# GRU plus gated feed-forward kernel: order of the TensorE work items and of ScalarE's hidden-tile work inside each recurrence step

A Trainium2 kernel in raw Bass, reviewed for correctness before it was run.

## The reference

~~~python
import numpy as np
import jax
import jax.numpy as jnp
def _softmax(x, axis=-1):
    return jax.nn.softmax(x, axis=axis)
def _gelu(x):
    return jax.nn.gelu(x, approximate=True)
def _silu(x):
    return jax.nn.silu(x)
def _sigmoid(x):
    return jax.nn.sigmoid(x)
def _layernorm(x, axis=-1, eps=1e-05):
    m = jnp.mean(x, axis=axis, keepdims=True)
    v = jnp.var(x, axis=axis, keepdims=True)
    return (x - m) / jnp.sqrt(v + eps)
def _scatter_add(tgt, idx, src, axis=0):
    return tgt.at[idx].add(src)
def _segment_sum(src, seg, n):
    return jax.ops.segment_sum(src, seg, n)
kernel_name = 'mk_adaln_ffn_d1_seqx_r8_eb8bde'
def setup_inputs(seed: int=0):
    np.random.seed(seed)
    _w = jnp.asarray
    def _rec_inputs():
        import jax
        import jax.numpy as jnp
        _rk = jax.random.key(seed)
        x = -1.394e-06 + 0.9999 * jax.random.normal(jax.random.fold_in(_rk, 1), (128, 32, 256), jnp.float32)
        _lenS = 32 - jax.random.randint(jax.random.fold_in(_rk, 7), (128,), 0, max(1, 32 // 4) + 1, jnp.int32)
        _lenS2 = 32 - jax.random.randint(jax.random.fold_in(_rk, 8), (128,), 0, max(1, 32 // 4) + 1, jnp.int32)
        cond_2048 = -0.00499425 + 1.0058 * jax.random.normal(jax.random.fold_in(_rk, 11), (128, 256), jnp.float32)
        return (x, cond_2048)
    x, cond_2048 = _rec_inputs()
    def _L0_cond_setup():
        import jax, jax.numpy as jnp
        import numpy as np
        B, T, D = (16, 128, 256)
        key = jax.random.key(seed)
        k0, k1, k2, k3 = jax.random.split(key, 4)
        scale = 1.0 / np.sqrt(D)
        return {'initial_state': jax.random.normal(k0, (B, D), jnp.float32), 'inputs': jax.random.normal(k1, (B, T, D), jnp.float32), 'W_ih': jax.random.normal(k2, (D, 3 * D), jnp.float32) * scale, 'W_hh': jax.random.normal(k3, (D, 3 * D), jnp.float32) * scale, 'b_ih': jnp.zeros((3 * D,), jnp.float32), 'b_hh': jnp.zeros((3 * D,), jnp.float32)}
    _L0_cond_all = _L0_cond_setup()
    _L0_cond_in = {k: v for k, v in _L0_cond_all.items() if k in ('W_ih', 'W_hh', 'b_ih', 'b_hh')}
    del _L0_cond_all
    def _L0_ffn_setup():
        import jax, jax.numpy as jnp
        import numpy as np
        GROUP_SIZE = 64
        def ternary_quant(w_fp32, g=GROUP_SIZE):
            w = w_fp32.astype(jnp.bfloat16)
            w_g = w.reshape(-1, g)
            scale = jnp.clip(jnp.mean(jnp.abs(w_g), axis=-1, keepdims=True), 1e-08, None)
            q = jnp.clip(jnp.round(w_g / scale), -1, 1)
            w_hat = (q * scale).reshape(w.shape)
            return w + jax.lax.stop_gradient(w_hat - w)
        def rms_norm(x):
            eps = jnp.finfo(x.dtype).eps.astype(jnp.float32)
            xf = x.astype(jnp.float32)
            inv = jax.lax.rsqrt(jnp.mean(xf * xf, axis=-1, keepdims=True) + eps)
            return (xf * inv).astype(x.dtype)
        key = jax.random.key(seed)
        k1, k2, k3 = jax.random.split(key, 3)
        B, S, D = (2, 256, 256)
        H = 4 * D
        x = jax.random.normal(k1, (B, S, D), dtype=jnp.float32).astype(jnp.bfloat16)
        w_gate_up = jax.random.normal(k2, (2 * H, D), dtype=jnp.float32) * 0.02
        w_proj = jax.random.normal(k3, (D, H), dtype=jnp.float32) * 0.02
        return {'x': x, 'w_gate_up': w_gate_up, 'w_proj': w_proj}
    _L0_ffn_all = _L0_ffn_setup()
    _L0_ffn_in = {k: v for k, v in _L0_ffn_all.items() if k in ('w_gate_up', 'w_proj')}
    del _L0_ffn_all
    return {'x': x, 'cond_2048': cond_2048, 'L0_cond_W_ih': _L0_cond_in['W_ih'], 'L0_cond_W_hh': _L0_cond_in['W_hh'], 'L0_cond_b_ih': _L0_cond_in['b_ih'], 'L0_cond_b_hh': _L0_cond_in['b_hh'], 'L0_ffn_w_gate_up': _L0_ffn_in['w_gate_up'], 'L0_ffn_w_proj': _L0_ffn_in['w_proj']}
def reference(x, cond_2048, L0_cond_W_ih, L0_cond_W_hh, L0_cond_b_ih, L0_cond_b_hh, L0_ffn_w_gate_up, L0_ffn_w_proj):
    import jax
    import jax.numpy as jnp
    def _L0_cond_ref(initial_state, inputs, W_ih, W_hh, b_ih, b_hh):
        import jax, jax.numpy as jnp
        import numpy as np
        B, T, D = (16, 128, 256)
        def cell(h, x):
            gi = x @ W_ih + b_ih
            gh = h @ W_hh + b_hh
            i_r, i_z, i_n = jnp.split(gi, 3, axis=-1)
            h_r, h_z, h_n = jnp.split(gh, 3, axis=-1)
            r = jax.nn.sigmoid(i_r + h_r)
            z = jax.nn.sigmoid(i_z + h_z)
            n = jnp.tanh(i_n + r * h_n)
            h_new = (1.0 - z) * n + z * h
            return (h_new, h_new)
        xs = jnp.swapaxes(inputs, 0, 1)
        _, hs = jax.lax.scan(cell, initial_state, xs)
        return jnp.swapaxes(hs, 0, 1)
    def _L0_ffn_ref(x, w_gate_up, w_proj):
        import jax, jax.numpy as jnp
        import numpy as np
        GROUP_SIZE = 64
        def ternary_quant(w_fp32, g=GROUP_SIZE):
            w = w_fp32.astype(jnp.bfloat16)
            w_g = w.reshape(-1, g)
            scale = jnp.clip(jnp.mean(jnp.abs(w_g), axis=-1, keepdims=True), 1e-08, None)
            q = jnp.clip(jnp.round(w_g / scale), -1, 1)
            w_hat = (q * scale).reshape(w.shape)
            return w + jax.lax.stop_gradient(w_hat - w)
        def rms_norm(x):
            eps = jnp.finfo(x.dtype).eps.astype(jnp.float32)
            xf = x.astype(jnp.float32)
            inv = jax.lax.rsqrt(jnp.mean(xf * xf, axis=-1, keepdims=True) + eps)
            return (xf * inv).astype(x.dtype)
        wq_gu = ternary_quant(w_gate_up)
        gu = jnp.einsum('bsd,hd->bsh', x, wq_gu)
        gate, up = jnp.split(gu, 2, axis=-1)
        h = jax.nn.silu(gate) * up
        hn = rms_norm(h)
        wq_p = ternary_quant(w_proj)
        return jnp.einsum('bsh,dh->bsd', hn, wq_p)
    x = x + _L0_ffn_ref(_L0_cond_ref(cond_2048, x, L0_cond_W_ih, L0_cond_W_hh, L0_cond_b_ih, L0_cond_b_hh), L0_ffn_w_gate_up, L0_ffn_w_proj)
    return x
_drawn_inputs = setup_inputs
def setup_inputs(seed=0):
    import zlib
    import numpy as np
    out = dict(_drawn_inputs(seed))
    spreads = {'L0_cond_b_ih': (0.0, 0.1), 'L0_cond_b_hh': (0.0, 0.1)}
    factors = {}
    for name, (base, spread) in spreads.items():
        noise = np.random.default_rng([zlib.crc32(name.encode()), seed]).standard_normal(out[name].shape)
        drawn = base * np.exp(spread * noise) if base else spread * noise
        out[name] = jnp.asarray(drawn.astype(out[name].dtype))
    for name, factor in factors.items():
        out[name] = (out[name] * factor).astype(out[name].dtype)
    return out
~~~

## The kernel before

This version passed the check below.

~~~python
from contextlib import ExitStack
import concourse.bass as bass
from concourse import mybir
ALU = mybir.AluOpType
ACT = mybir.ActivationFunctionType
F32 = mybir.dt.float32
F32R = mybir.dt.float32r
BF16 = mybir.dt.bfloat16
P = 128
KD = 2
GS = 4
QG = 64
EPS = 2.0 ** -23
RING = 4
PE_BEFORE = [["C6", "G0", "in", "C7", "S"], ["G2", "U2", "in", "D0"],
             ["G4", "U4", "in", "D2"], ["G6", "U6", "in", "G7", "U7"]]
PE_AFTER = [["U0", "n", "G1", "U1"], ["n", "G3", "U3", "D1"], ["n", "G5", "U5", "D3"], ["n", "D4", "D5"]]
PE_ALONE = ["G0", "C6", "U0", "C7", "S", "G1", "U1", "G2", "U2", "D0", "G3", "U3", "D1", "G4", "U4", "D2",
            "G5", "U5", "D3", "G6", "U6", "D4", "G7", "U7", "D5", "D6", "D7", "T"]
def f32(ap):
    return ap.bitcast(F32)
def gru_ffn(nc, x, x_t, cond, cond_t, w_ih, w_hh, b_ih, b_hh, w_gate_up_t, w_proj_t, out):
    B, T, D = x.shape
    H = w_proj_t.shape[0]
    HT = H // P
    NG = T // GS
    G3 = 3 * D
    assert B == P and D == KD * P and HT == 8 and w_gate_up_t.shape[1] == 2 * H and GS == 4
    with ExitStack() as ctx:
        def sb(name, shape, dt=F32):
            return ctx.enter_context(nc.sbuf_tensor(name, shape, dt))
        def psum(name, shape):
            return ctx.enter_context(nc.psum_tensor(name, shape, F32))
        def sem(name):
            return ctx.enter_context(nc.semaphore(name))
        ps_rz = psum("ps_rz", [P, 512])
        ps_n = psum("ps_n", [P, 512])
        ps_gate = psum("ps_gate", [P, 2, 512])
        ps_up = psum("ps_up", [P, 512])
        ps_out = psum("ps_out", [P, GS, D])
        ps_hT = psum("ps_hT", [P, KD, P])
        x_all = sb("x_all", [P, T, D])
        xT_all = sb("xT_all", [P, KD, T, P])
        cT = sb("cT", [P, KD, P])
        xT_hi = sb("xT_hi", [P, 2, KD, P], F32R)
        xT_lo = sb("xT_lo", [P, 2, KD, P], F32R)
        wi_hi = sb("wi_hi", [P, KD, G3], F32R)
        wi_lo = sb("wi_lo", [P, KD, G3], F32R)
        wh_hi = sb("wh_hi", [P, KD, G3], F32R)
        wh_lo = sb("wh_lo", [P, KD, G3], F32R)
        b_rz = sb("b_rz", [P, 2, 2 * D])
        bias = sb("bias", [P, 2, 512])
        zeros = sb("zeros", [P, 512], BF16)
        ident = sb("ident", [P, P])
        ones = sb("ones", [P, 1])
        table = sb("table", [P, 1])
        rz = sb("rz", [P, 2 * D])
        r_hn = sb("r_hn", [P, D])
        n_pre = sb("n_pre", [P, D])
        n_act = sb("n_act", [P, D])
        omz = sb("omz", [P, D])
        zh = sb("zh", [P, D])
        omz_n = sb("omz_n", [P, D])
        h_nat = sb("h_nat", [P, 2, D])
        new_hi = sb("new_hi", [P, KD, GS - 1, P], F32R)
        new_lo = sb("new_lo", [P, KD, GS - 1, P], F32R)
        grp_hi = sb("grp_hi", [P, KD, GS, P], F32R)
        grp_lo = sb("grp_lo", [P, KD, GS, P], F32R)
        wguT = sb("wguT", [P, KD, 2 * H], F32R)
        wpT = sb("wpT", [P, HT, D], F32R)
        q_abs = sb("q_abs", [P, 2, 512], BF16)
        q_sign = sb("q_sign", [P, 2, 512], BF16)
        q_mean = sb("q_mean", [P, 2, 512], BF16)
        q_scale = sb("q_scale", [P, 2, 512], BF16)
        q_keep = sb("q_keep", [P, 2, 512], BF16)
        q_sk = sb("q_sk", [P, 2, 512], BF16)
        q_ones = sb("q_ones", [P, P], BF16)
        work = sb("work", [P, 8, 512])
        sg, gsg, hid, hid_sq = (work[:, 2 * i:2 * i + 2, :] for i in range(4))
        hid_hi = sb("hid_hi", [P, RING, 512], F32R)
        hid_lo = sb("hid_lo", [P, RING, 512], F32R)
        sq_sum = sb("sq_sum", [P, 512])
        ms = sb("ms", [P, GS])
        inv = sb("inv", [P, GS])
        minus_half = sb("minus_half", [P, GS])
        o_st = sb("o_st", [P, GS, D])
        wi, wh = (work[:, 4 * i:4 * i + 3, :].rearrange("p j c -> p (j c)")
                  .rearrange("p (k n) -> p k n", k=KD) for i in range(2))
        raw = x_all[:].rearrange("p t d -> p (t d)")
        wgu = raw[:, 0:KD * 2 * H].rearrange("p (k n) -> p k n", k=KD)
        wpj = raw[:, KD * 2 * H:KD * 2 * H + HT * D].rearrange("p (j d) -> p j d", j=HT)
        q_diff, q_mag = (o_st[:, 2 * i:2 * i + 2, :].rearrange("p a c -> p (a c)").bitcast(BF16)
                         .rearrange("p (a c) -> p a c", a=2) for i in range(2))
        ld_x0, ld_x1, ld_xr, ld_x, ld_c, ld_cT, ld_wi, ld_wh, ld_b = (
            sem(n) for n in ("ld_x0", "ld_x1", "ld_xr", "ld_x", "ld_c", "ld_cT", "ld_wi", "ld_wh", "ld_b"))
        ld_w = [sem(f"ld_w{i}") for i in range(5)]
        zeroed, consts = sem("zeroed"), sem("consts")
        wi_hi_ok, wi_ok, wh_hi_ok, wh_ok = sem("wi_hi_ok"), sem("wi_ok"), sem("wh_hi_ok"), sem("wh_ok")
        bias_ok, opened = sem("bias_ok"), sem("opened")
        q_sum = sem("q_sum")
        q_abs_ok, q_sign_ok, q_mean_ok = sem("q_abs_ok"), sem("q_sign_ok"), sem("q_mean_ok")
        q_scale_ok, q_keep_ok, q_sk_ok, q_w_ok = (sem(n) for n in
                                                  ("q_scale_ok", "q_keep_ok", "q_sk_ok", "q_w_ok"))
        q_diff_ok, q_mag_ok = sem("q_diff_ok"), sem("q_mag_ok")
        rz_sum, n_sum, hT = sem("rz_sum"), sem("n_sum"), sem("hT")
        rz_ok, n_ok, h_hi, x_hi = (sem(n) for n in ("rz_ok", "n_ok", "h_hi", "x_hi"))
        rz_seed, n_seed = sem("rz_seed"), sem("n_seed")
        r_hn_ok, n_pre_ok, zh_ok, omz_n_ok, h_ok, h_lo, x_lo = (
            sem(n) for n in ("r_hn_ok", "n_pre_ok", "zh_ok", "omz_n_ok", "h_ok", "h_lo", "x_lo"))
        grp_hi_ok, grp_lo_ok = sem("grp_hi_ok"), sem("grp_lo_ok")
        gate, up = sem("gate"), sem("up")
        sg_ok, hid_hi_ok, hid_sq_ok = sem("sg_ok"), sem("hid_hi_ok"), sem("hid_sq_ok")
        gsg_ok, hid_ok, hid_lo_ok = sem("gsg_ok"), sem("hid_ok"), sem("hid_lo_ok")
        sq_added = sem("sq_added")
        down, sq_tok, ms_ok, inv_ok, o_ok, stored = (
            sem(n) for n in ("down", "sq_tok", "ms_ok", "inv_ok", "o_ok", "stored"))
        def up_bank(G, j):
            return ps_rz if isinstance(G, int) and G == NG - 1 and j % 2 else ps_up
        def state(hi_lo, s):
            new, grp = (new_hi, grp_hi) if hi_lo == "hi" else (new_lo, grp_lo)
            return new[:, :, s, :] if s < GS - 1 else grp[:, :, s, :]
        units = [("gu", k, r) for r in (0, HT) for k in range(KD)]
        units += [("gu", k, r) for r in (4, HT + 4) for k in range(KD)]
        units += [("pj", 0, j) for j in range(0, HT, 2)]
        NU = len(units)
        row_tiles = (0, HT, 4, HT + 4)
        prep_units = {0: [(2, 3), (4, 5), (6, 7), (8, 9)], 1: [(10, 11), (), (), ()]}
        FIRST_LATE = 10
        def q_sum_bank(u):
            i = 2 * (u % 2)
            return ps_out[:, i:i + 2, :].rearrange("p a d -> p (a d)")
        def unit_part(u, gate_up, proj):
            kind, k, r = units[u]
            if kind == "gu":
                return gate_up[:, k, r * P:(r + 4) * P]
            return proj[:, r:r + 2, :].rearrange("p j d -> p (j d)")
        block = ctx.enter_context(nc.Block())
        @block.sync
        def _(sp):
            gu = w_gate_up_t.rearrange("(k p) n -> p k n", p=P)
            xt = x_t.rearrange("(k p) t b -> p k t b", p=P)
            def load_gate_up(i):
                cols = slice(row_tiles[i] * P, (row_tiles[i] + 4) * P)
                sp.dma_start(wgu[:, :, cols], gu[:, :, cols]).then_inc(ld_w[i], 16)
            sp.dma_start(wi, w_ih.rearrange("(k p) n -> p k n", p=P)).then_inc(ld_wi, 16)
            sp.dma_start(xT_all[:, :, 0:2, :], xt[:, :, 0:2, :]).then_inc(ld_x0, 16)
            for i, b in enumerate((b_ih, b_hh)):
                row = b.rearrange("(o n) -> o n", o=1).to_broadcast([P, G3])
                sp.dma_start(b_rz[:, i, :], row[:, 0:2 * D]).then_inc(ld_b, 16)
                sp.dma_start(bias[:, 1, i * D:(i + 1) * D], row[:, 2 * D:G3]).then_inc(ld_b, 16)
            sp.dma_start(cT[:], cond_t.rearrange("(k p) b -> p k b", p=P)).then_inc(ld_cT, 16)
            sp.dma_start(wh, w_hh.rearrange("(k p) n -> p k n", p=P)).then_inc(ld_wh, 16)
            sp.dma_start(h_nat[:, 1, :], cond).then_inc(ld_c, 16)
            load_gate_up(0)
            sp.dma_start(xT_all[:, :, 2:2 * GS, :], xt[:, :, 2:2 * GS, :]).then_inc(ld_x1, 16)
            for i in range(1, 4):
                load_gate_up(i)
            sp.dma_start(wpj, w_proj_t.rearrange("(j p) d -> p j d", p=P)).then_inc(ld_w[4], 16)
            sp.dma_start(xT_all[:, :, 2 * GS:T, :], xt[:, :, 2 * GS:T, :]).then_inc(ld_xr, 16)
            sp.wait_ge(q_sign_ok, NU)
            sp.dma_start(x_all[:], x).then_inc(ld_x, 16)
            def store(G):
                sp.wait_ge(o_ok, G + 1)
                sp.dma_start(out[:, bass.ts(G, GS), :], o_st[:]).then_inc(stored, 16)
            with sp.Fori(0, NG) as G:
                store(G)
            sp.wait_ge(stored, 16 * NG)
        @block.gpsimd
        def _(pool):
            nc.gpsimd.memset(zeros[:], 0.0).then_inc(zeroed, 1)
            nc.gpsimd.memset(q_ones[:], 0.0).then_inc(zeroed, 1)
            nc.gpsimd.memset(ident[:], 0.0).then_inc(zeroed, 1)
            nc.gpsimd.memset(ones[:], 1.0).then_inc(consts, 1)
            nc.gpsimd.memset(minus_half[:], -0.5).then_inc(consts, 1)
            pool.wait_ge(zeroed, 3)
            nc.gpsimd.affine_select(out=ident[:], in_=ident[:], compare_op=ALU.not_equal, fill=1.0,
                                    base=0, pattern=[[-1, P]], channel_multiplier=1).then_inc(consts, 1)
            for h in range(P // QG):
                pool.wait_ge(consts, 3 + h)
                block_ones = q_ones[h * QG:(h + 1) * QG, h * QG:(h + 1) * QG]
                nc.gpsimd.memset(block_ones, 1.0).then_inc(consts, 1)
            pool.wait_ge(consts, 5)
            pool.wait_ge(ld_b, 64)
            nc.gpsimd.tensor_tensor(bias[:, 0, :], b_rz[:, 0, :], b_rz[:, 1, :],
                                    ALU.add).then_inc(bias_ok, 1)
            def straight_through(u):
                b = u % 2
                pool.wait_ge(q_scale_ok, u + 1)
                if u >= 2:
                    pool.wait_ge(q_w_ok, u - 1)
                nc.gpsimd.tensor_tensor(q_diff[:, b], q_scale[:, b], q_abs[:, b],
                                        ALU.subtract).then_inc(q_diff_ok, 1)
                pool.wait_ge(q_diff_ok, u + 1)
                nc.gpsimd.tensor_tensor(q_mag[:, b], q_abs[:, b], q_diff[:, b],
                                        ALU.add).then_inc(q_mag_ok, 1)
            for u in range(FIRST_LATE):
                straight_through(u)
            def tile(G, j):
                n = 8 * G + j
                pool.wait_ge(hid_hi_ok, n + 1)
                nc.gpsimd.tensor_tensor(hid_lo[:, j % RING], hid[:, j % 2], f32(hid_hi[:, j % RING]),
                                        ALU.subtract).then_inc(hid_lo_ok, 1)
                if j:
                    pool.wait_ge(hid_sq_ok, n + 1)
                    if j > 1:
                        pool.wait_ge(sq_added, 7 * G + j - 1)
                    nc.gpsimd.tensor_tensor(sq_sum[:], sq_sum[:], hid_sq[:, j % 2],
                                            ALU.add).then_inc(sq_added, 1)
            def finish(G):
                pool.wait_ge(ms_ok, G + 1)
                nc.gpsimd.tensor_tensor(inv[:], ms[:], minus_half[:], ALU.pow).then_inc(inv_ok, 1)
            def iteration(g, carry):
                if carry:
                    tile(g - 2, 7)
                    finish(g - 2)
                for j in range(HT - 1):
                    if isinstance(g, int) and g == 1 and j == 0:
                        straight_through(FIRST_LATE)
                    tile(g - 1, j)
                    if isinstance(g, int) and g == 1 and j == 0:
                        straight_through(FIRST_LATE + 1)
            iteration(1, False)
            with pool.Fori(2, NG) as g:
                iteration(g, True)
            iteration(NG, True)
            finish(NG - 1)
        @block.scalar
        def _(act):
            def rz_gates(t):
                act.wait_ge(rz_sum, t + 1)
                nc.scalar.activation(rz[:], ps_rz[:], ACT.Sigmoid).then_inc(rz_ok, 1)
            def seed_rz(t):
                if isinstance(t, int) and t == 0:
                    act.wait_ge(opened, 2)
                else:
                    act.wait_ge(rz_ok, t)
                nc.scalar.copy(ps_rz[:], bias[:, 0, :]).then_inc(rz_seed, 1)
            def seed_n(t):
                if not (isinstance(t, int) and t == 0):
                    act.wait_ge(n_pre_ok, t)
                nc.scalar.copy(ps_n[:], bias[:, 1, :]).then_inc(n_seed, 1)
            def n_gate(t):
                act.wait_ge(n_pre_ok, t + 1)
                nc.scalar.activation(n_act[:], n_pre[:], ACT.Tanh).then_inc(n_ok, 1)
            def state_hi(t, s):
                act.wait_ge(hT, t + 1)
                nc.scalar.copy(state("hi", s), ps_hT[:]).then_inc(h_hi, 1)
            def input_hi(t, b):
                nc.scalar.copy(xT_hi[:, b], xT_all[:, :, t, :]).then_inc(x_hi, 1)
            def silu_part(G, j):
                act.wait_ge(gate, 8 * G + j + 1)
                nc.scalar.activation(sg[:, j % 2], ps_gate[:, j % 2], ACT.Sigmoid).then_inc(sg_ok, 1)
            def hidden_parts(G, j):
                act.wait_ge(hid_ok, 8 * G + j + 1)
                nc.scalar.copy(hid_hi[:, j % RING], hid[:, j % 2]).then_inc(hid_hi_ok, 1)
                if j == 0:
                    if not (isinstance(G, int) and G == 0):
                        act.wait_ge(sq_tok, G)
                    nc.scalar.activation(sq_sum[:], hid[:, 0], ACT.Square).then_inc(hid_sq_ok, 1)
                    return
                if j >= 3:
                    act.wait_ge(sq_added, 7 * G + j - 2)
                elif not (isinstance(G, int) and G == 0):
                    act.wait_ge(sq_added, 7 * G)
                nc.scalar.activation(hid_sq[:, j % 2], hid[:, j % 2], ACT.Square).then_inc(hid_sq_ok, 1)
            def q_abs_of(u):
                b = u % 2
                kind, _, r = units[u]
                act.wait_ge(ld_w[row_tiles.index(r) if kind == "gu" else 4], 16)
                if u >= 2:
                    act.wait_ge(q_mag_ok, u - 1)
                    act.wait_ge(q_keep_ok, u - 1)
                nc.scalar.activation(q_abs[:, b], unit_part(u, wgu, wpj), ACT.Abs).then_inc(q_abs_ok, 1)
            def q_signs(u):
                b = u % 2
                if u >= 2:
                    act.wait_ge(q_sk_ok, u - 1)
                nc.scalar.activation(q_sign[:, b], unit_part(u, wgu, wpj), ACT.Sign).then_inc(q_sign_ok, 1)
            def q_means(u):
                b = u % 2
                act.wait_ge(q_sum, u + 1)
                if u >= 2:
                    act.wait_ge(q_scale_ok, u - 1)
                nc.scalar.activation(q_mean[:, b], q_sum_bank(u), ACT.Copy,
                                     scale=1.0 / QG).then_inc(q_mean_ok, 1)
            act.wait_ge(consts, 1)
            nc.scalar.activation(table[:], ones[:], ACT.Sigmoid)
            act.wait_ge(ld_wi, 16)
            for k in range(KD):
                nc.scalar.copy(wi_hi[:, k], wi[:, k]).then_inc(wi_hi_ok, 1)
            act.wait_ge(ld_x0, 16)
            input_hi(0, 0)
            act.wait_ge(bias_ok, 1)
            seed_rz(0)
            seed_n(0)
            act.wait_ge(ld_cT, 16)
            nc.scalar.copy(state("hi", GS - 1), cT[:]).then_inc(h_hi, 1)
            act.wait_ge(ld_wh, 16)
            for k in range(KD):
                nc.scalar.copy(wh_hi[:, k], wh[:, k]).then_inc(wh_hi_ok, 1)
            input_hi(1, 1)
            q_abs_of(0)
            q_abs_of(1)
            q_signs(0)
            q_signs(1)
            q_means(0)
            q_means(1)
            def iteration(g, ffn, carry):
                for s in range(GS):
                    t = GS * g + s
                    last = isinstance(g, int) and g == NG - 1
                    units_now = prep_units[g][s] if isinstance(g, int) and g in prep_units else ()
                    if ffn and s:
                        hidden_parts(g - 1, 2 * s - 1)
                    elif carry:
                        hidden_parts(g - 2, 7)
                    rz_gates(t)
                    if isinstance(g, int) and g == 0 and s == 0:
                        act.wait_ge(ld_x1, 16)
                    if isinstance(g, int) and g == 1 and s == 2:
                        act.wait_ge(ld_xr, 16)
                    if not (last and s == 3):
                        seed_rz(t + 1)
                    if not (last and s >= 2):
                        input_hi(t + 2, s % 2)
                    n_gate(t)
                    if not (last and s == 3):
                        seed_n(t + 1)
                    if not ffn:
                        for u in units_now:
                            q_abs_of(u)
                        for u in units_now:
                            q_signs(u)
                    elif units_now:
                        q_abs_of(units_now[0])
                        q_signs(units_now[0])
                    if ffn:
                        silu_part(g - 1, 2 * s)
                        if s == 3:
                            silu_part(g - 1, 7)
                    if ffn and units_now:
                        q_means(units_now[0])
                    state_hi(t, s)
                    if s == 3:
                        nc.scalar.copy(grp_hi[:, :, 0:3, :], f32(new_hi[:])).then_inc(grp_hi_ok, 1)
                    if not ffn:
                        for u in units_now:
                            q_means(u)
                    for u in units_now[1:] if ffn else ():
                        q_abs_of(u)
                        q_signs(u)
                        if u == units_now[1]:
                            hidden_parts(g - 1, 2 * s)
                        q_means(u)
                    if ffn:
                        if len(units_now) < 2:
                            hidden_parts(g - 1, 2 * s)
                        if s < 3:
                            silu_part(g - 1, 2 * s + 1)
            iteration(0, False, False)
            iteration(1, True, False)
            with act.Fori(2, NG - 1) as g:
                iteration(g, True, True)
            iteration(NG - 1, True, True)
            hidden_parts(NG - 2, 7)
            for j in range(HT):
                silu_part(NG - 1, j)
                if j:
                    hidden_parts(NG - 1, j - 1)
            hidden_parts(NG - 1, HT - 1)
        @block.vector
        def _(dve):
            def candidate(t, s):
                dve.wait_ge(rz_ok, t + 1)
                nc.vector.tensor_scalar(omz[:], rz[:, D:2 * D], -1.0, 1.0, ALU.mult, ALU.add)
                nc.vector.tensor_tensor(zh[:], rz[:, D:2 * D], h_nat[:, (s + 1) % 2, :],
                                        ALU.mult).then_inc(zh_ok, 1)
                dve.wait_ge(n_sum, t + 1)
                nc.vector.tensor_tensor(r_hn[:], rz[:, 0:D], ps_n[:, D:2 * D], ALU.mult).then_inc(r_hn_ok, 1)
                dve.wait_ge(r_hn_ok, t + 1)
                nc.vector.tensor_tensor(n_pre[:], r_hn[:], ps_n[:, 0:D], ALU.add).then_inc(n_pre_ok, 1)
            def new_state(t, s):
                dve.wait_ge(n_ok, t + 1)
                dve.wait_ge(zh_ok, t + 1)
                nc.vector.tensor_tensor(omz_n[:], omz[:], n_act[:], ALU.mult).then_inc(omz_n_ok, 1)
                dve.wait_ge(omz_n_ok, t + 1)
                nc.vector.tensor_tensor(h_nat[:, s % 2, :], omz_n[:], zh[:], ALU.add).then_inc(h_ok, 1)
            def state_lo(t, s):
                dve.wait_ge(h_hi, t + 2)
                nc.vector.tensor_tensor(state("lo", s), ps_hT[:], f32(state("hi", s)),
                                        ALU.subtract).then_inc(h_lo, 1)
            def input_lo(t, b):
                dve.wait_ge(x_hi, t + 1)
                nc.vector.tensor_tensor(xT_lo[:, b], xT_all[:, :, t, :], f32(xT_hi[:, b]),
                                        ALU.subtract).then_inc(x_lo, 1)
            def gated(G, j):
                dve.wait_ge(sg_ok, 8 * G + j + 1)
                nc.vector.tensor_tensor(gsg[:, j % 2], sg[:, j % 2], ps_gate[:, j % 2],
                                        ALU.mult).then_inc(gsg_ok, 1)
            def hidden(G, j):
                n = 8 * G + j
                dve.wait_ge(gsg_ok, n + 1)
                dve.wait_ge(up, n + 1)
                if not (isinstance(G, int) and n < 2):
                    dve.wait_ge(hid_sq_ok, n - 1)
                    dve.wait_ge(hid_lo_ok, n - 1)
                nc.vector.tensor_tensor(hid[:, j % 2], gsg[:, j % 2], up_bank(G, j)[:],
                                        ALU.mult).then_inc(hid_ok, 1)
            def mean_square(G):
                dve.wait_ge(sq_tok, G + 1)
                nc.vector.tensor_scalar(ms[:], ps_gate[:, 1, 0:GS], 1.0 / H, EPS, ALU.mult,
                                        ALU.add).then_inc(ms_ok, 1)
            def rows_out(G):
                dve.wait_ge(down, G + 1)
                dve.wait_ge(inv_ok, G + 1)
                if not (isinstance(G, int) and G == 0):
                    dve.wait_ge(stored, 16 * G)
                for s in range(GS):
                    last = nc.vector.scalar_tensor_tensor(
                        out=o_st[:, s, :], in0=ps_out[:, s, :], scalar=inv[:, s:s + 1],
                        in1=x_all[:, GS * G + s, :], op0=ALU.mult, op1=ALU.add)
                last.then_inc(o_ok, 1)
            def quantise(*us):
                for u in us:
                    dve.wait_ge(q_mean_ok, u + 1)
                    if u >= 2:
                        dve.wait_ge(q_diff_ok, u - 1)
                    nc.vector.tensor_scalar(q_scale[:, u % 2], q_mean[:, u % 2], 1e-8, None,
                                            ALU.max).then_inc(q_scale_ok, 1)
                for u in us:
                    dve.wait_ge(q_scale_ok, u + 1)
                    nc.vector.scalar_tensor_tensor(out=q_keep[:, u % 2], in0=q_scale[:, u % 2],
                                                   scalar=257.0 / 512.0, in1=q_abs[:, u % 2], op0=ALU.mult,
                                                   op1=ALU.is_lt).then_inc(q_keep_ok, 1)
                for u in us:
                    dve.wait_ge(q_keep_ok, u + 1)
                    dve.wait_ge(q_sign_ok, u + 1)
                    nc.vector.tensor_tensor(q_sk[:, u % 2], q_keep[:, u % 2], q_sign[:, u % 2],
                                            ALU.mult).then_inc(q_sk_ok, 1)
            def signed(u):
                b = u % 2
                dve.wait_ge(q_mag_ok, u + 1)
                dve.wait_ge(q_sk_ok, u + 1)
                nc.vector.tensor_tensor(unit_part(u, wguT, wpT), q_mag[:, b], q_sk[:, b], ALU.mult).then_inc(q_w_ok, 1)
            for k in range(KD):
                dve.wait_ge(wi_hi_ok, k + 1)
                nc.vector.tensor_tensor(wi_lo[:, k], wi[:, k], f32(wi_hi[:, k]), ALU.subtract).then_inc(wi_ok, 1)
            input_lo(0, 0)
            dve.wait_ge(h_hi, 1)
            nc.vector.tensor_tensor(state("lo", GS - 1), cT[:], f32(state("hi", GS - 1)),
                                    ALU.subtract).then_inc(h_lo, 1)
            for k in range(KD):
                dve.wait_ge(wh_hi_ok, k + 1)
                nc.vector.tensor_tensor(wh_lo[:, k], wh[:, k], f32(wh_hi[:, k]), ALU.subtract).then_inc(wh_ok, 1)
            input_lo(1, 1)
            dve.wait_ge(ld_c, 16)
            quantise(0)
            quantise(1)
            def iteration(g, ffn, carry):
                late = [0, 1] if isinstance(g, int) and g == 0 else []
                if isinstance(g, int) and g == 1:
                    late = list(prep_units[0][-1])
                for s in range(GS):
                    t = GS * g + s
                    last = isinstance(g, int) and g == NG - 1
                    units_now = prep_units[g][s] if isinstance(g, int) and g in prep_units else ()
                    if ffn and s:
                        gated(g - 1, 2 * s - 1)
                        hidden(g - 1, 2 * s - 1)
                    candidate(t, s)
                    if not (last and s >= 2):
                        input_lo(t + 2, s % 2)
                    new_state(t, s)
                    for u in late:
                        signed(u)
                    late = []
                    if ffn:
                        gated(g - 1, 2 * s)
                        if s:
                            hidden(g - 1, 2 * s)
                        if s == 3:
                            gated(g - 1, 7)
                            hidden(g - 1, 7)
                    if carry and s == 0:
                        mean_square(g - 2)
                    if ffn and units_now:
                        quantise(units_now[0])
                    state_lo(t, s)
                    if s == 3:
                        nc.vector.tensor_copy(grp_lo[:, :, 0:3, :], f32(new_lo[:])).then_inc(grp_lo_ok, 1)
                    if ffn and s == 0:
                        hidden(g - 1, 0)
                        for u in units_now[1:]:
                            signed(u - 1)
                            quantise(u)
                            late = [u]
                    else:
                        quantise(*units_now)
                        late = units_now
                    if carry and s == 0:
                        rows_out(g - 2)
            iteration(0, False, False)
            dve.wait_ge(ld_xr, 16)
            iteration(1, True, False)
            dve.wait_ge(ld_x, 16)
            with dve.Fori(2, NG - 1) as g:
                iteration(g, True, True)
            iteration(NG - 1, True, True)
            for j in range(HT):
                gated(NG - 1, j)
                hidden(NG - 1, j)
                if j == 0:
                    mean_square(NG - 2)
                if j == 1:
                    rows_out(NG - 2)
            dve.wait_ge(hid_hi_ok, HT * NG)
            dve.wait_ge(hid_lo_ok, HT * NG - 1)
            nc.vector.tensor_tensor(hid_lo[:, (HT - 1) % RING], hid[:, (HT - 1) % 2],
                                    f32(hid_hi[:, (HT - 1) % RING]), ALU.subtract).then_inc(hid_lo_ok, 1)
            dve.wait_ge(hid_sq_ok, HT * NG)
            dve.wait_ge(sq_added, (HT - 1) * NG - 1)
            nc.vector.tensor_tensor(sq_sum[:], sq_sum[:], hid_sq[:, (HT - 1) % 2], ALU.add).then_inc(sq_added, 1)
            mean_square(NG - 1)
            rows_out(NG - 1)
        @block.tensor
        def _(pe):
            def three_passes(dst, hi, lo, w_hi, w_lo, cols, stop):
                for k in range(KD):
                    pe.matmul(dst, hi[:, k, :], w_hi[:, k, cols], start=False, stop=False, skip_group_check=True)
                    pe.matmul(dst, hi[:, k, :], w_lo[:, k, cols], start=False, stop=False, skip_group_check=True)
                for k in range(KD):
                    mm = pe.matmul(dst, lo[:, k, :], w_hi[:, k, cols], start=False, stop=stop and k == KD - 1,
                                   skip_group_check=True)
                return mm
            def input_rz(t, b):
                pe.wait_ge(rz_seed, t + 1)
                pe.wait_ge(x_lo, t + 1)
                three_passes(ps_rz[:], xT_hi[:, b], xT_lo[:, b], wi_hi, wi_lo, slice(0, 512), False)
            def input_n(t, b):
                pe.wait_ge(n_seed, t + 1)
                three_passes(ps_n[:, 0:D], xT_hi[:, b], xT_lo[:, b], wi_hi, wi_lo, slice(512, G3), False)
            def state_product(t, s):
                hi, lo = state("hi", (s - 1) % GS), state("lo", (s - 1) % GS)
                pe.wait_ge(h_hi, t + 1)
                cols = slice(0, 512)
                for k in range(KD):
                    pe.matmul(ps_rz[:], hi[:, k, :], wh_hi[:, k, cols], start=False, stop=False, skip_group_check=True)
                    pe.matmul(ps_rz[:], hi[:, k, :], wh_lo[:, k, cols], start=False, stop=False, skip_group_check=True)
                pe.wait_ge(h_lo, t + 1)
                for k in range(KD):
                    mm = pe.matmul(ps_rz[:], lo[:, k, :], wh_hi[:, k, cols], start=False, stop=(k == KD - 1),
                                   skip_group_check=True)
                mm.then_inc(rz_sum, 1)
                three_passes(ps_n[:, D:2 * D], hi, lo, wh_hi, wh_lo, slice(512, G3), True).then_inc(n_sum, 1)
            def transpose_state(t, s):
                pe.wait_ge(h_ok, t + 1)
                for k in range(KD):
                    mm = pe.transpose(ps_hT[:, k, :], h_nat[:, s % 2, k * P:(k + 1) * P], ident[:])
                mm.then_inc(hT, 1)
            def hidden_product(bank, G, j, row_tile, signal):
                for k in range(KD):
                    w = wguT[:, k, row_tile * P:(row_tile + 1) * P]
                    for i, part in enumerate((grp_hi, grp_lo)):
                        mm = pe.matmul(bank, w, part[:, k].rearrange("p s b -> p (s b)"),
                                       start=(k == 0 and i == 0), stop=(k == KD - 1 and i == 1))
                mm.then_inc(signal, 1)
            def gate_product(G, j):
                n = 8 * G + j
                if isinstance(G, int) and G == 0 and j in (0, 4):
                    pe.wait_ge(q_w_ok, j + 4)
                if j == 1 and not (isinstance(G, int) and G == 0):
                    pe.wait_ge(ms_ok, G)
                if j == 0:
                    pe.wait_ge(grp_hi_ok, G + 1)
                    pe.wait_ge(grp_lo_ok, G + 1)
                if not (isinstance(G, int) and n < 2):
                    pe.wait_ge(gsg_ok, n - 1)
                hidden_product(ps_gate[:, j % 2], G, j, j, gate)
            def up_product(G, j):
                n = 8 * G + j
                alone = isinstance(G, int) and G == NG - 1
                if alone and j:
                    pe.wait_ge(hid_ok, n - 1)
                elif not (isinstance(G, int) and n < 1):
                    pe.wait_ge(hid_ok, n)
                hidden_product(up_bank(G, j)[:], G, j, HT + j, up)
            def down_product(G, j):
                if isinstance(G, int) and G == 0:
                    pe.wait_ge(q_w_ok, HT + j // 2 + 1)
                    pe.wait_ge(q_mean_ok, NU)
                elif j == 0:
                    pe.wait_ge(o_ok, G)
                for part, ok in ((hid_hi, hid_hi_ok), (hid_lo, hid_lo_ok)):
                    pe.wait_ge(ok, 8 * G + j + 1)
                    for s in range(GS):
                        mm = pe.matmul(ps_out[:, s, :], part[:, j % RING, s * P:(s + 1) * P], wpT[:, j, :],
                                       start=(j == 0 and s % 2 == 0 and part is hid_hi),
                                       stop=(j == HT - 1 and part is hid_lo), skip_group_check=True)
                if j == HT - 1:
                    mm.then_inc(down, 1)
            def token_squares(G):
                pe.wait_ge(sq_added, 7 * (G + 1))
                pe.wait_ge(gsg_ok, 8 * (G + 1))
                for s in range(GS):
                    mm = pe.matmul(ps_gate[:, 1, s:s + 1], sq_sum[:, s * P:(s + 1) * P], ones[:],
                                   start=True, stop=True)
                mm.then_inc(sq_tok, 1)
            def q_group_sums(u):
                b = u % 2
                pe.wait_ge(q_abs_ok, u + 1)
                if u >= 2:
                    pe.wait_ge(q_mean_ok, u - 1)
                pe.matmul(q_sum_bank(u), q_ones[:], q_abs[:, b],
                          start=True, stop=True).then_inc(q_sum, 1)
            def ffn_item(g, item):
                kind, j = item[0], int(item[1:] or 0)
                if kind == "G":
                    gate_product(g - 1, j)
                elif kind == "U":
                    up_product(g - 1, j)
                elif kind == "D":
                    down_product(g - 1, j)
                elif kind == "C":
                    down_product(g - 2, j)
                else:
                    token_squares(g - 2 if kind == "S" else g - 1)
            def iteration(g, ffn, carry):
                for s in range(GS):
                    t = GS * g + s
                    last = isinstance(g, int) and g == NG - 1
                    summed = list(prep_units[g][s]) if isinstance(g, int) and g in prep_units else []
                    state_product(t, s)
                    for item in PE_BEFORE[s]:
                        if item == "in":
                            if not (last and s == 3):
                                input_rz(t + 1, (s + 1) % 2)
                            if ffn and summed:
                                q_group_sums(summed.pop(0))
                        elif ffn and (carry or item[0] not in "CS"):
                            ffn_item(g, item)
                    transpose_state(t, s)
                    if not ffn:
                        for u in summed:
                            q_group_sums(u)
                    for item in PE_AFTER[s]:
                        if item == "n":
                            if not (last and s == 3):
                                input_n(t + 1, (s + 1) % 2)
                        elif ffn:
                            ffn_item(g, item)
                        if ffn and summed:
                            q_group_sums(summed.pop(0))
            pe.wait_ge(consts, 5)
            for bank in (ps_rz, ps_n):
                pe.matmul(bank[:], q_ones[:], zeros[:], start=True, stop=True).then_inc(opened, 1)
            pe.wait_ge(wi_ok, KD)
            input_rz(0, 0)
            input_n(0, 0)
            pe.wait_ge(wh_ok, KD)
            q_group_sums(0)
            q_group_sums(1)
            iteration(0, False, False)
            iteration(1, True, False)
            with pe.Fori(2, NG - 1) as g:
                iteration(g, True, True)
            iteration(NG - 1, True, True)
            pe.wait_ge(rz_ok, T)
            for item in PE_ALONE:
                ffn_item(NG, item)
_INS = [('x', (0, 1, 2)), ('x', (2, 1, 0)), ('cond_2048', (0, 1)), ('cond_2048', (1, 0)),
        ('L0_cond_W_ih', (0, 1)), ('L0_cond_W_hh', (0, 1)), ('L0_cond_b_ih', (0,)), ('L0_cond_b_hh', (0,)),
        ('L0_ffn_w_gate_up', (1, 0)), ('L0_ffn_w_proj', (1, 0))]
_OUTS = [((128, 32, 256), 'float32')]
def kernel(**inputs):
    import numpy as _np
    import concourse.bacc as _bacc
    from concourse import mybir as _mybir
    from concourse.bass_utils import run_bass_kernel_spmd as _run
    nc = _bacc.Bacc("TRN2", target_bir_lowering=False, num_devices=1)
    arrays, args = {}, []
    for i, (name, axes) in enumerate(_INS):
        a = _np.ascontiguousarray(_np.transpose(inputs[name], axes))
        arrays[f"in_{i}_{name}_dram"] = a
        args.append(nc.dram_tensor(f"in_{i}_{name}_dram", a.shape, _mybir.dt.from_np(a.dtype), kind="ExternalInput").ap())
    for i, (shape, dtype) in enumerate(_OUTS):
        dt = _mybir.dt.from_np(_np.dtype(dtype))
        args.append(nc.dram_tensor(f"out_{i}_dram", shape, dt, kind="ExternalOutput").ap())
    gru_ffn(nc, *args)
    r = _run(nc, [arrays], core_ids=[0])
    got = tuple(r.results[0][f"out_{i}_dram"] for i in range(len(_OUTS)))
    return got[0]
~~~

## The change

The recurrence is the critical path, and the feed-forward work of the previous group of four steps fills its gaps. In steps 1 to 3 ScalarE now runs the step's sigmoid, seeds, input split and tanh first, and only then converts and squares the odd hidden tile, so that step's gate chain no longer queues behind that tile. TensorE takes down-product tile 4 between the last gate and up products of a group, where it would otherwise wait for VectorE. Arithmetic, buffers and semaphores stay as they are.

~~~diff
--- before.py
+++ after.py
@@ -12,10 +12,10 @@
 QG = 64
 EPS = 2.0 ** -23
 RING = 4
 PE_BEFORE = [["C6", "G0", "in", "C7", "S"], ["G2", "U2", "in", "D0"],
-             ["G4", "U4", "in", "D2"], ["G6", "U6", "in", "G7", "U7"]]
-PE_AFTER = [["U0", "n", "G1", "U1"], ["n", "G3", "U3", "D1"], ["n", "G5", "U5", "D3"], ["n", "D4", "D5"]]
+             ["G4", "U4", "in", "D2"], ["G6", "U6", "in", "G7", "D4", "U7"]]
+PE_AFTER = [["U0", "n", "G1", "U1"], ["n", "G3", "U3", "D1"], ["n", "G5", "U5", "D3"], ["n", "D5"]]
 PE_ALONE = ["G0", "C6", "U0", "C7", "S", "G1", "U1", "G2", "U2", "D0", "G3", "U3", "D1", "G4", "U4", "D2",
             "G5", "U5", "D3", "G6", "U6", "D4", "G7", "U7", "D5", "D6", "D7", "T"]
 def f32(ap):
     return ap.bitcast(F32)
@@ -309,11 +309,9 @@
                 for s in range(GS):
                     t = GS * g + s
                     last = isinstance(g, int) and g == NG - 1
                     units_now = prep_units[g][s] if isinstance(g, int) and g in prep_units else ()
-                    if ffn and s:
-                        hidden_parts(g - 1, 2 * s - 1)
-                    elif carry:
+                    if carry and s == 0:
                         hidden_parts(g - 2, 7)
                     rz_gates(t)
                     if isinstance(g, int) and g == 0 and s == 0:
                         act.wait_ge(ld_x1, 16)
@@ -325,8 +323,10 @@
                         input_hi(t + 2, s % 2)
                     n_gate(t)
                     if not (last and s == 3):
                         seed_n(t + 1)
+                    if ffn and s:
+                        hidden_parts(g - 1, 2 * s - 1)
                     if not ffn:
                         for u in units_now:
                             q_abs_of(u)
                         for u in units_now:
~~~

## The check

The check is the build for the chip, then a run in the instruction-level simulator with its race detector on. The run must end, and the outputs must be finite and agree with the reference within bounds. The ways it can end:

A. it passes
B. a data race: two accesses to the same memory (SBUF, PSUM or DRAM) that nothing orders, a PSUM bank conflict among them
C. a semaphore race: a wait that different increments can meet, or an increment or clear that is not ordered with a wait and can change what the wait sees
D. deadlock or hang: instructions wait on each other for ever, whether the build finds the cycle, the simulator stops, or the run times out
E. NaN or inf turns up in an output or on the way
F. wrong values: finite, but they differ from the reference by more than the check allows
G. a read of memory that was never written or still holds another tile's data, or an access out of bounds
H. the build refuses the kernel: no space, an operand or instruction that the hardware rules do not allow, or a check of the builder such as low-precision accumulation
I. the chip stops the program with an error

## The review, before the run

Only program order on two in-order engines changes, so the main risks are a wait cycle and an ordering that held only through the old order.

**Deadlock, TensorE step 3.** The order is now G6, U6, `in`, G7, D4, U7, transpose. With G = g-1, D4 waits for `hid_hi_ok` and `hid_lo_ok` at 8G+5.
- The fifth `hid_hi_ok` comes from `hidden_parts(g - 1, 4)` at the end of ScalarE's step 2. That call needs `hid_ok` 8G+5 from VectorE's `hidden(4)` in step 2, which needs U4 from `PE_BEFORE[2]`.
- The fifth `hid_lo_ok` is GpSimd's `tile(4)`, behind `tile(3)`. That one needs `hidden_parts(3)`, now in ScalarE's step 2 after `seed_n`.
- Nothing here depends on U7 or on transpose 3.

**Deadlock, ScalarE.** `hidden_parts(2s-1)` waits for `hid_ok` 8G+2s. VectorE's `hidden(2s-1)` opens step s, before `candidate`, and needs U1, U3 or U5 from the previous `PE_AFTER` and `silu_part(2s-1)` from the end of ScalarE's previous step.
- The call also waits for `sq_added`: 7G+1 for j=3 and 7G+3 for j=5. Both are met by tiles already squared. For j=1 the wait is 7G, met by the previous group's tile 7.
- Among the consumers of the later increment, D1, D3 and D5 stand in `PE_AFTER`, behind the transpose, whose `h_ok` needs `n_gate`, which now comes earlier, and not that step's own odd tile.
- In step 3, `hidden(7)` needs `hid_sq_ok` and `hid_lo_ok` at 8G+6, that is tile 5. ScalarE does tile 5 before `silu_part(6)` and `silu_part(7)`. U7 needs `hid_ok` 8G+7, that is `hidden(6)`, which needs tile 4 released and U6. No cycle.

**First feed-forward pass (g=1).** D4 waits for `q_w_ok` 11 and `q_mean_ok` 12. Units 8, 9 and 10 are signed in step 0, and both last means are taken there, well before step 3. `summed` is used up in step 0, so the shorter `PE_AFTER[3]` drops no group sum.

**Ring of four.** `hidden_parts(j)` overwrites `hid_hi[j % 4]` with no direct wait on the down product. The order runs D(j-4), U(j), `up`, `hid_ok`. D0 precedes U4, D1 U5, D2 U6 and D3 U7. D4 precedes the next U0 by more than before. `hid_lo` follows through `hid_hi_ok`.

**`hid` and `hid_sq`.** `hidden(j)` explicitly waits for `hid_sq_ok` and `hid_lo_ok` of tile j-2, so ScalarE's later read of `hid[1]` stays protected. `sq_added` protects `hid_sq`.

**Orderings lost with the early `hid_ok` wait.** `rz`, `n_act`, `xT_hi`, `ps_rz` and `ps_n` are protected by `rz_sum`, `rz_ok`, `n_pre_ok`, `h_lo` and `x_lo`. Iteration 0 already ran the same gate sequence without any hidden-tile wait.

**PSUM.** The moved ScalarE work touches SBUF only. D4 writes `ps_out`. `rows_out(g-2)` finished with it before D0 (`o_ok`), and the next `rows_out` waits for `down`. G7's group closes before D4, and U7 uses another bank. The PSUM page of the Trainium skill confines a start flag's clearing to its own bank and quadrants, and D4 carries no start flag.

**Group buffers.** U7 still precedes the transpose, so `state_hi` and the copy into `grp_hi` cannot overtake its reads.

**Counts and edges.** Each hidden tile is still handled once. For s=0, `if carry and s == 0` equals the old branch; for g=0 neither branch fires; in the last iteration the moved call stands outside the `seed_n` condition. `PE_ALONE` is untouched.

**Numerics.** D0 to D7 accumulate in the same order, so the values do not change. There are no new shapes or operands.

The place deserving least trust is D4 before U7, since it puts a direct wait for a GpSimd result ahead of the transpose of step 3. The trace above closes it.

Chances: A 94%, B 2%, C 0.5%, D 2.5%, E 0.2%, F 0.4%, G 0.1%, H 0.2%, I 0.1%.

Forecast: A

## The result

The version passed the check.

## An earlier try

An earlier version of this change failed with a data race:

~~~text
RaceCondition: Single-core race (core 0)
READ(grp_hi) without proper synchronization with prior op WRITE(grp_hi) which is Activation instruction #115, but this READ is only synchronized with Activation instructions through #113.
Prior Instruction I-566 : ACT TensorCopy wait:S[hT]>=8 out=[dt.float32r@grp_hi_set+384:[[1024, 128], [512, 2], [1, 128]]] in=[dt.float32@ps_hT_set:[[256, 128], [1, 256]]]  update:S[h_hi]++1
Current Instruction I-2094 :  PE Matmult wait:S[hid_ok]>=7 out=[dt.float32@ps_up_set:[[512, 128], [1, 512]]] in=[dt.float32r@grp_hi_set:[[1024, 128], [1, 512]], dt.float32r@wguT_set+1920:[[4096, 128], [1, 128]]] start_tensor_calc=True stop_tensor_calc=False tile_size=(128, 128) tile_position=(0, 0) 
~~~

From that version to this one:

~~~diff
--- before.py
+++ after.py
@@ -13,8 +13,8 @@
 EPS = 2.0 ** -23
 RING = 4
 PE_BEFORE = [["C6", "G0", "in", "C7", "S"], ["G2", "U2", "in", "D0"],
-             ["G4", "U4", "in", "D2"], ["G6", "U6", "in", "G7"]]
-PE_AFTER = [["U0", "n", "G1", "U1"], ["n", "G3", "U3", "D1"], ["n", "G5", "U5", "D3"], ["n", "U7", "D4", "D5"]]
+             ["G4", "U4", "in", "D2"], ["G6", "U6", "in", "G7", "D4", "U7"]]
+PE_AFTER = [["U0", "n", "G1", "U1"], ["n", "G3", "U3", "D1"], ["n", "G5", "U5", "D3"], ["n", "D5"]]
 PE_ALONE = ["G0", "C6", "U0", "C7", "S", "G1", "U1", "G2", "U2", "D0", "G3", "U3", "D1", "G4", "U4", "D2",
             "G5", "U5", "D3", "G6", "U6", "D4", "G7", "U7", "D5", "D6", "D7", "T"]
 def f32(ap):
@@ -480,6 +480,7 @@
                             hidden(g - 1, 2 * s)
                         if s == 3:
                             gated(g - 1, 7)
+                            hidden(g - 1, 7)
                     if carry and s == 0:
                         mean_square(g - 2)
                     if ffn and units_now:
@@ -487,8 +488,6 @@
                     state_lo(t, s)
                     if s == 3:
                         nc.vector.tensor_copy(grp_lo[:, :, 0:3, :], f32(new_lo[:])).then_inc(grp_lo_ok, 1)
-                        if ffn:
-                            hidden(g - 1, 7)
                     if ffn and s == 0:
                         hidden(g - 1, 0)
                         for u in units_now[1:]:
~~~

## Which parts matter

Each of these was run through the same check:

- the change without its part at lines 16 to 17 (from `["G4", "U4", "in", "D2"], ["G6", "U6", "in", "G7", "U7"]]`) of the kernel before: passed the check
- the change without its part at lines 313 to 315 (from `if ffn and s:`) of the kernel before: read memory that it had not written, or went out of bounds ("RuntimeError: Attempt to read data for sbuf tensor hid_hi (id: 43) accessed memory that's uninitialized")
- the change without its part at lines 329 to 329 (from `if not ffn:`) of the kernel before: read memory that it had not written, or went out of bounds ("RuntimeError: Attempt to read data for sbuf tensor hid_hi (id: 43) accessed memory that's uninitialized")

## Why

**Group buffers against U7.** This is the riskiest place, and the earlier try decides it. U7 of group G = g-1 reads all four slots of `grp_hi` and `grp_lo`. In step 3 of group g, `state_hi` writes slot 3 through `state("hi", s)`, behind `act.wait_ge(hT, t + 1)`.

In the passing version U7 stands in `PE_BEFORE[3]`, ahead of `transpose_state`, whose last matmul raises `hT`. TensorE therefore finishes U7's reads before ScalarE may write. The ScalarE copy into slots 0 to 2 follows `state_hi` in program order. `grp_lo` follows too, because `state_lo` waits for `dve.wait_ge(h_hi, t + 2)`.

The earlier try had U7 in `PE_AFTER[3]`, behind the transpose. The numbers in the message place it. `wait:S[hT]>=8` is t = 7, which is g = 1, s = 3, and `grp_hi_set+384` is slot 3. `wait:S[hid_ok]>=7` with `wguT_set+1920` is row tile 15, so U7 of group 0. The write was free to run and nothing ordered it with the read. By reading, U7 could also have taken the next group's state there; the run shows only the race.

**ScalarE's odd tiles.** Removing the old call and adding the new one must go together, since `hid_hi_ok` is a plain count and ScalarE must raise it once per tile.
- With the old call kept, tile 1 of group 0 is handled twice. The count then reaches 3 before tile 2 is copied, so GpSimd's `tile(0, 2)`, waiting for 3, may read `hid_hi[:, 2]` before it is written.
- With the new call missing, tile 2 raises the count to 2. Readers of tile 1 that wait for 2 may then read `hid_hi[:, 1]`, which nothing has written by then.

Both runs stopped on uninitialised `hid_hi`. The message does not name the reading instruction, so the tile numbers come from counting.

**No cycle from the later call.** ScalarE's `n_gate(t)` now stands before `hidden_parts(g - 1, 2 * s - 1)`. `n_gate` needs VectorE's `candidate`, which follows `hidden(2s-1)`. That call waits for `gsg_ok` and `up` of its own tile, fed by the previous step's `silu_part` and up product, and for the release of tile 2s-3 (for s = 1, the previous group's tile 7, or none in group 0), which ScalarE handled in the previous step or at the front of step 0. D1 and D3 stand behind the transposes of steps 1 and 2 and need tiles 1 and 3, which ScalarE now handles after those steps' tanh. No tanh waits for the down product of its own step's odd tile.

**D4 before U7.** D4 waits for `hid_hi_ok` and `hid_lo_ok` at 8G+5. Tile 4 is converted by `hidden_parts(g - 1, 2 * s)` at the end of ScalarE's step 2 and needs U4 from `PE_BEFORE[2]`. D0 and D2 already had the same pattern: an even tile used one step later, ahead of the transpose. In the first pass `q_w_ok` 11 and `q_mean_ok` 12 are met earlier: unit 10 is signed and the last mean is taken in step 0. The version passed with D4 moved, and the change without this part passed too, so the pass does not depend on D4's move.

**Ring and numerics.** `hid_hi[:, j % RING]` is reused through D(j-4), then U(j), `up` and `hid_ok`. D4 moves further ahead of the next group's U0. D0 to D7 keep their order, so `ps_out` accumulates as before.

**Not settled.** No run shows a time, so the gain is open. The earlier try also had `hidden(g - 1, 7)` after `state_lo`. That move was undone together with U7's, so its own effect was not run; the printed race involves only TensorE and ScalarE.

## On a chip

No chip run or timing is shown, so whether the new order shortens a step is open. The guard on `grp_hi` relies on U7 having finished when the later transpose raises `hT`; the Trainium skill's page on TensorE reports that matmuls start and complete in program order on the chip, which supports this.

## The review in hindsight

The forecast was right. The deciding step was "U7 still precedes the transpose, so `state_hi` and the copy into `grp_hi` cannot overtake its reads." The earlier try broke exactly that order and failed with a race on `grp_hi`.

"Each hidden tile is still handled once" was the other sentence that carried weight: both runs with half of the ScalarE move left out ended in an uninitialised read of `hid_hi`.

The review named D4 before U7 as the place of least trust. The run without that part also passed, so the pass did not hinge on it, though the trace given for it was sound. One small gap: `grp_lo`, which U7 reads too, was not followed by name. It is closed by `dve.wait_ge(h_hi, t + 2)` in `state_lo`.

## What to carry to other kernels

When work is reordered on an in-order engine, list the orderings that had no semaphore of their own and came from what stood before a signalling instruction. Here a read was protected only by standing ahead of the transpose that raises `hT`, and moving it behind gave a data race. When a call that raises a counting semaphore is moved, check that it still runs exactly once per trip: both the doubled and the missing call let readers reach memory not yet written.
